# A change to a kernel

A Trainium2 kernel in raw Bass. Each change is traced through the code before it is run; then its result is given, and at the end why.

## The inputs

The reference program's inputs, by name, type and shape:

~~~text
r_items: int32 [2048]
r_users: int32 [2048]
r_history_users: int32 [2048, 100]
L0_rec_item_table: float32 [12500, 128]
L0_rec_user_table: float32 [62500, 128]
L0_rec_W1: float32 [384, 1024]
L0_rec_b1: float32 [1024]
L0_rec_g1: float32 [1024]
L0_rec_be1: float32 [1024]
L0_rec_a1: float32 [1]
L0_rec_W2: float32 [1024, 512]
L0_rec_b2: float32 [512]
L0_rec_g2: float32 [512]
L0_rec_be2: float32 [512]
L0_rec_a2: float32 [1]
L0_rec_W3: float32 [512, 1]
L0_rec_b3: float32 [1]
~~~

## The kernel

This version passes the check below. Parts that the changes do not touch are left out, as marked.

~~~python
from contextlib import ExitStack
import concourse.bass as bass
from concourse import mybir
P = 128
F32 = mybir.dt.float32
I32 = mybir.dt.int32
ALU = mybir.AluOpType
ACT = mybir.ActivationFunctionType
AX_X = mybir.AxisListType.X
GROUP = 4
GROUPS = 4
RING = GROUP * GROUPS
MIN_SLOTS = 20
TOP = 8
END_PARTS = ((0, 2), (2, 1), (3, 1))
OWN_SLOTS = 5
DICE_EPS = 0.001
BN_EPS = 1e-05
CHUNK = 256
FILLERS = (10, 5)
def recommender_kernel(nc, items, users, history, item_table, user_table, W1, b1, g1, be1, a1,
                       W2, b2, g2, be2, a2, W3, b3, out):
    B, HIST = history.shape
    N_ITEM, D = item_table.shape
    N_USER = user_table.shape[0]
    D_IN, D1 = W1.shape
    D2 = W2.shape[1]
    TILES = B // P
    KX, M1, M2 = D_IN // P, D1 // P, D2 // P
    spans = [(0, P), (P, P)] + [(b, CHUNK) for b in range(CHUNK, B, CHUNK)]
    N_SPANS = len(spans)
    NARROW = 2
    DIRECT = 4
    QUARTER = 4 * P
    Z_DVE = 2
    FIRST = 2 * P
    EARLY = 8
    LOW, HIGH = HIST // 2, HIST - MIN_SLOTS
    BINS = HIGH - LOW + 1
    LAST, LAST_ITEM = N_USER - 1, N_ITEM - 1
    SLOTS = TILES * HIST
    COLS = SLOTS + HIST + 2 * RING
    PAIRS = SLOTS // GROUP + TILES + 1
    assert D == P and D_IN == 3 * P and B % CHUNK == 0 and TILES * P == B
    assert CHUNK == 2 * P and N_USER % 2 == 0 and BINS * TILES <= 512 and 2 * TILES * TILES <= 512
    with ExitStack() as ctx:
        def sb(name, shape, dt=F32):
            return ctx.enter_context(nc.sbuf_tensor(name, shape, dt))
        def sem(name):
            return ctx.enter_context(nc.semaphore(name))
        h1 = sb("h1", [P, M1, B])
        w1 = sb("w1", [P, KX, D1])
        w2 = sb("w2", [P, M1, D2])
        wide = sb("wide", [P, 4 * B])
        work = sb("work", [P, 3 * M1 * CHUNK])
        WHOSE, OUT = HIST, HIST + 2
        ROW = HIST + 4
        people = wide[:, 0:TILES * ROW].rearrange("p (t x) -> p t x", x=ROW)
        at = TILES * ROW
        own_rows = [wide[:, at + i * TILES * D:at + (i + 1) * TILES * D].rearrange("p (s d) -> p s d", d=D) for i in range(2)]
        at += 2 * TILES * D
        slot_no = wide[:, at:at + COLS]
        at += COLS
        own_places = [room.rearrange("p (s b) -> p s b", b=P)
                      for room in (wide[:, at:at + OWN_SLOTS * P], work[:, 3 * M1 * CHUNK - OWN_SLOTS * P:3 * M1 * CHUNK])]
        assert at + OWN_SLOTS * P <= 4 * B
        n_idx = TILES * HIST
        assert 2 * M1 == TILES
        places = h1[:, :, B - 2 * P:B].rearrange("p m (j b) -> p m j b", b=P)
        assert n_idx <= B - 2 * P
        hist_raw = h1[:, 0, 0:n_idx].bitcast(I32)
        hist_fix = h1[:, 1, 0:n_idx]
        is_last = h1[:, 2, 0:n_idx]
        hist_low = h1[:, 3, 0:n_idx]
        bin_ranks = h1[:, 4, 0:BINS * TILES]
        slot_part = h1[:, 5, 0:TILES * TILES]
        reached = h1[:, 6, 0:BINS * TILES]
        stream = work[:, 0:COLS].bitcast(I32)
        raw = work[:, COLS:COLS + GROUP * PAIRS]
        score = work[:, COLS + GROUP * PAIRS:COLS + 2 * GROUP * PAIRS]
        assert COLS + 2 * GROUP * PAIRS <= 3 * M1 * CHUNK
        h2 = wide[:, 0:M2 * B].rearrange("p (m b) -> p m b", m=M2)
        dev = [work[:, i * M1 * CHUNK:(i + 1) * M1 * CHUNK] for i in range(3)]
        gate = h1.rearrange("p m b -> p (m b)")[:, 0:TILES * D2].rearrange("p (t f) -> p t f", f=D2)
        zw = h1.rearrange("p m b -> p (m b)")[:, TILES * D2:2 * TILES * D2].rearrange("p (m b) -> p m b", m=M2)
        assert 2 * TILES * D2 <= M1 * B
        back = w1.rearrange("p k n -> p (k n)")[:, 4 * CHUNK:4 * CHUNK + TILES * P].rearrange("p (t b) -> p t b", b=P)
        assert 4 * CHUNK + TILES * P <= KX * D1
        col_tree = w1.rearrange("p k n -> p (k n)")[:, 0:4 * CHUNK]
        ids_raw = sb("ids_raw", [P, 2 * TILES], I32)
        ids_fix = sb("ids_fix", [P, 2 * TILES])
        ids_far = sb("ids_far", [P, 2 * TILES])
        ids_upto = sb("ids_upto", [P, 2 * TILES])
        goes_on = sb("goes_on", [P, 2 * TILES])
        own_sum = sb("own_sum", [P, 2 * TILES])
        own_idx = sb("own_idx", [P, 2 * TILES], I32)
        next_row = sb("next_row", [P, 2, D])
        next_idx = sb("next_idx", [P, 2], I32)
        lasts_row = sb("lasts_row", [P, TILES])
        rank_row = sb("rank_row", [P, TILES])
        rank_sb = sb("rank_sb", [P, TILES])
        more_places = [sb(f"more_places{i}", [P, P]) for i in range(2)]
        own_rank = sb("own_rank", [P, 2, TILES])
        most_f = sb("most_f", [1, 2])
        more = sb("more", [1, 2], I32)
        half_no = sb("half_no", [P, 1])
        last_no = sb("last_no", [P, 1])
        bin_no = sb("bin_no", [P, BINS])
        col_no = sb("col_no", [P, P])
        tile_floor = sb("tile_floor", [P, TILES])
        not_after = sb("not_after", [P, TILES, TILES])
        not_before = sb("not_before", [P, P])
        bin_rows = sb("bin_rows", [P, BINS])
        bin_ends = sb("bin_ends", [P, BINS])
        bin_base = sb("bin_base", [P, BINS])
        whose = sb("whose", [P, TILES, 2])
        fewest = sb("fewest", [P, TILES])
        fewest_no = sb("fewest_no", [P, TILES])
        left = sb("left", [P, TILES])
        slots = sb("slots", [P, TILES])
        tile_slots = sb("tile_slots", [P, TILES], I32)
        ends_f = sb("ends_f", [P, TILES + 1])
        ends = sb("ends", [P, TILES + 1], I32)
        top = sb("top", [P, TOP])
        slot_idx = sb("slot_idx", [P, RING], I32)
        rows = sb("rows", [P, RING, D])
        dev_sq = rows.rearrange("p j d -> p (j d)")
        assert RING * D >= M1 * CHUNK
        prod = sb("prod", [P, GROUP, D])
        scaled = sb("scaled", [P, GROUP, D])
        ranked = sb("ranked", [P, 2, ROW])
        own = sb("own", [P, 2, D])
        last_row = sb("last_row", [P, D])
        last_item = sb("last_item", [P, D])
        last_prod = sb("last_prod", [P, D])
        last_score = sb("last_score", [P, 1])
        last_weight = sb("last_weight", [P, 1])
        last_scaled = sb("last_scaled", [P, D])
        both_T = sb("both_T", [P, 2 * P])
        pooled_T = sb("pooled_T", [P, P])
        ident = sb("ident", [P, P])
        mean_of1 = sb("mean_of1", [P, P])
        ones = sb("ones", [P, P])
        n_par = 3 * M1 + 4 * M2
        par_rows = sb("par_rows", [n_par, P])
        par = sb("par", [P, n_par])
        alphas = sb("alphas", [P, 2])
        rest = sb("rest", [P, 2])
        over = sb("over", [P, 2])
        bias3 = sb("bias3", [P, 1])
        stats1 = sb("stats1", [P, M1, TILES, 6])
        stats2 = sb("stats2", [P, M2, N_SPANS - 1, 6])
        mv = sb("mv", [P, M1, 2])
        mv_end = sb("mv_end", [P, M1, 2])
        bn_v = sb("bn_v", [P, M1])
        bn_s = sb("bn_s", [P, M1])
        bn_r = sb("bn_r", [P, M1])
        bn_m = sb("bn_m", [P, M1])
        scale1 = sb("scale1", [P, M1])
        shift1 = sb("shift1", [P, M1])
        scale2 = sb("scale2", [P, M2])
        shift2 = sb("shift2", [P, M2])
        col_sum = sb("col_sum", [P, CHUNK])
        sq_sum = sb("sq_sum", [P, CHUNK])
        var_eps = sb("var_eps", [P, 1])
        root = [sb(f"root{i}", [P, CHUNK]) for i in range(2)]
        stats3 = sb("stats3", [P, TILES, 6])
        mv3 = sb("mv3", [P, TILES, 2])
        var2 = sb("var2", [P, TILES])
        root2 = sb("root2", [P, TILES])
        inv2 = sb("inv2", [P, TILES])
        guess = sb("guess", [P, TILES - EARLY])
        minus_arg = sb("minus_arg", [P, TILES])
        y_sum = sb("y_sum", [P, TILES])
        root_dry = sb("root_dry", [P, 1])
        at_place = sb("at_place", [P, TILES, TILES])
        y_placed = sb("y_placed", [P, TILES, TILES])
        y_out = sb("y_out", [P, TILES])
        b1c, g1c, be1c = (par[:, i * M1:(i + 1) * M1] for i in range(3))
        b2c, g2c, be2c, w3c = (par[:, 3 * M1 + i * M2:3 * M1 + (i + 1) * M2] for i in range(4))
        ps = ctx.enter_context(nc.psum_tensor("ps", [P, 8, 512], F32))
        most_ps = ps[0:1, 0, 0:2 * P].rearrange("p (i b) -> p i b", b=P)
        bins_ps = ps[:, 2, 0:BINS]
        before_ps = ps[:, 2, 64:64 + BINS]
        ids_neg = ps[:, 1, 0:2 * TILES]
        ids_slot = ps[:, 1, 32:32 + 2 * TILES]
        ids_in = ps[:, 1, 64:64 + 2 * TILES]
        lasts = ps[:, 1, 96:96 + TILES]
        lasts_cut = ps[:, 1, 112:112 + TILES]
        rank = ps[:, 0, 2 * P:2 * P + TILES]
        rank_bins = ps[:, 1, 144:144 + TILES]
        same = ps[:, 1, 256:512].rearrange("p (t u) -> p t u", u=TILES)
        own_slots = [ps[:, 3, i * TILES * TILES:(i + 1) * TILES * TILES].rearrange("p (s t) -> p s t", t=TILES) for i in range(2)]
        hist_sign = [ps[:, 4 + 2 * i:6 + 2 * i, :].rearrange("p a f -> p (a f)")[:, 0:n_idx // 2] for i in range(2)]
        in_bin = ps[:, 4, 0:BINS * TILES].rearrange("p (c t) -> p c t", t=TILES)
        rows_ps = ps[:, 6, 0:ROW]
        own_ps = ps[:, 7, 0:2 * D]
        filler_ps = ps[:, 7, 3 * P:4 * P]
        par_ps = ps[:, 2, 256:256 + n_par]
        pooled_ps = ps[:, 1, 0:P]
        l1_ps = ps[:, 2:4, :].rearrange("p a (m b) -> p (a m) b", b=P)
        user_now = ps[:, 4, 0:D]
        turn_ps = ps[:, 5, 0:2 * P]
        l2_ps = [ps[:, 2 * i:2 * i + 2, :].rearrange("p a (m b) -> p (a m) b", b=CHUNK) for i in range(2)]
        idle_ps = ps[:, 0, 0:P]
        avg_ps = [ps[:, 4 + 3 * i, 0:CHUNK] for i in range(2)]
        inv_ps = [ps[:, 5, i * CHUNK:(i + 1) * CHUNK] for i in range(2)]
        var_ps = ps[:, 6, 0:CHUNK]
        counted_ps = [ps[:, i, :] for i in range(3)]
        turned_ps = [ps[:, 3 + i, :] for i in range(2)]
        y_ps = ps[:, 0, 0:TILES]
        weighted_ps = [ps[:, 5 + i, :] for i in range(3)]
        ids_loaded = sem("ids_loaded")
        hist_loaded = [sem(f"hist_loaded{i}") for i in range(2)]
        par_loaded = sem("par_loaded")
        alphas_loaded = sem("alphas_loaded")
        last_loaded = sem("last_loaded")
        w1_loaded = sem("w1_loaded")
        w2_loaded = sem("w2_loaded")
        consts_made = sem("consts_made")
        prep = sem("prep")
        slots_counted = sem("slots_counted")
        most_turned = sem("most_turned")
        most_ready = sem("most_ready")
        own_found = sem("own_found")
        next_found = [sem(f"next_found{i}") for i in range(2)]
        own_moved = [sem(f"own_moved{i}") for i in range(2)]
        own_landed = [sem(f"own_landed{i}") for i in range(2)]
        own_ranked = sem("own_ranked")
        dried = sem("dried")
        signs_made = sem("signs_made")
        hist_fixed = sem("hist_fixed")
        keys_low = sem("keys_low")
        keys_fixed = sem("keys_fixed")
        flags_set = sem("flags_set")
        bins_counted = sem("bins_counted")
        bins_summed = sem("bins_summed")
        places_found = sem("places_found")
        more_found = [sem(f"more_found{i}") for i in range(2)]
        more_used = [sem(f"more_used{i}") for i in range(2)]
        own_places_found = [sem(f"own_places_found{i}") for i in range(2)]
        whose_kept = sem("whose_kept")
        plan_ready = sem("plan_ready")
        par_turned = sem("par_turned")
        par_ready = sem("par_ready")
        own_placed = [sem(f"own_placed{i}") for i in range(2)]
        rows_placed = sem("rows_placed")
        tile_kept = sem("tile_kept")
        slot_no_made = sem("slot_no_made")
        turned = sem("turned")
        both_kept = sem("both_kept")
        top_found = sem("top_found")
        keys_cut = sem("keys_cut")
        sorted_out = sem("sorted_out")
        idx_ready = sem("idx_ready")
        landed = [sem(f"landed{j}") for j in range(RING)]
        arrived = sem("arrived")
        stream_over = sem("stream_over")
        user_set = sem("user_set")
        item_set = sem("item_set")
        user_kept = sem("user_kept")
        last_dotted = sem("last_dotted")
        last_weighed = sem("last_weighed")
        last_ready = sem("last_ready")
        multiplied = sem("multiplied")
        dotted = sem("dotted")
        scored = sem("scored")
        slot_scaled = sem("slot_scaled")
        rows_free = sem("rows_free")
        end_scaled = sem("end_scaled")
        end_multiplied = sem("end_multiplied")
        end_dotted = sem("end_dotted")
        end_scored = sem("end_scored")
        pair_summed = sem("pair_summed")
        pooled = sem("pooled")
        pooled_kept = sem("pooled_kept")
        l1_done = sem("l1_done")
        l1_kept = sem("l1_kept")
        stats_done = sem("stats_done")
        passed = sem("passed")
        aggregated = [sem(f"aggregated{n}") for n in (1, 2)]
        bn_rooted = [sem(f"bn_rooted{n}") for n in (1, 2)]
        bn_step = [sem(f"bn_step{n}") for n in (1, 2)]
        bn_ready = [sem(f"bn_ready{n}") for n in (1, 2)]
        normed_act = sem("normed_act")
        normed_other = sem("normed_other")
        normed_first = sem("normed_first")
        col_step = sem("col_step")
        col_summed = sem("col_summed")
        avg_ready = sem("avg_ready")
        dev_ready = sem("dev_ready")
        squared = sem("squared")
        sq_step = sem("sq_step")
        sq_summed = sem("sq_summed")
        var_ready = sem("var_ready")
        rooted = sem("rooted")
        inverted = sem("inverted")
        arg_ready = sem("arg_ready")
        gated = sem("gated")
        dice_done = sem("dice_done")
        l2_done = sem("l2_done")
        l2_kept = sem("l2_kept")
        l2_stats_done = sem("l2_stats_done")
        z_normed = sem("z_normed")
        z_first = sem("z_first")
        z_turned = sem("z_turned")
        z_weighted = sem("z_weighted")
        z_for_count = sem("z_for_count")
        z_counted = sem("z_counted")
        zw_pool = sem("zw_pool")
        guessed = sem("guessed")
        var2_ready = sem("var2_ready")
        rooted2 = sem("rooted2")
        inv2_step = sem("inv2_step")
        arg2_ready = sem("arg2_ready")
        gated2 = sem("gated2")
        y_summed = sem("y_summed")
        backs_made = sem("backs_made")
        y_moved = sem("y_moved")
        y_home = sem("y_home")
        y_kept = sem("y_kept")
        stored = sem("stored")
        N_CONSTS = 16
        N_FIRST, N_IDENT = 3, 5
        def hold(eng, semaphore, value):
            if not isinstance(value, int):
                eng.wait_ge(semaphore, value)
                eng.sem_inc(passed, 1)
            elif value > 0:
                eng.wait_ge(semaphore, value)
        def end_of(eng, t):
            return eng.value_load(ends[0:1, t + 1:t + 2], min_val=MIN_SLOTS * (t + 1), max_val=HIST * (t + 1))
        def more_of(eng, i):
            return eng.value_load(more[0:1, i:i + 1], min_val=1, max_val=TILES - OWN_SLOTS)
        def chunk(c):
            return slice(spans[c][0], spans[c][0] + spans[c][1])
        def tiles_of(c):
            return range(spans[c][0] // P, (spans[c][0] + spans[c][1]) // P)
        def dev_of(c):
            return dev[c % 3][:, 0:M1 * spans[c][1]]
        def by_block(flat, m):
            return flat.rearrange("p (m b) -> p m b", m=m)
        def stats_of(c):
            return () if c == 0 else (0, slice(0, CHUNK)) if c == 1 else (c - 1, chunk(c))
        def by_other(c):
            return range(3, M1) if c == 0 else range(0, M1) if c in (2, 4) else range(5, M1) if c == 3 else range(M1 - 2, M1)
        def others(c):
            return sum(len(by_other(x)) for x in range(1, c + 1))
        block = ctx.enter_context(nc.Block())
        @block.sync
# ... lines 351 to 373 left out
        def _(pool):
# ... lines 375 to 385 left out
            nc.gpsimd.memset(ones[:, :], 1.0).then_inc(consts_made, 1)
            nc.gpsimd.iota(bin_no[:, :], [[1, BINS]], base=LOW, channel_multiplier=0,
                           allow_small_or_imprecise_dtypes=True).then_inc(consts_made, 1)
            nc.gpsimd.memset(not_before[:, :], -1.0).then_inc(consts_made, 1)
# ... lines 390 to 405 left out
            def gather_own(i, of, idx):
                nc.gpsimd.indirect_dma_start(of, None, (user_table, item_table)[i],
                                             bass.IndirectOffsetOnAxis(idx, 0)).then_inc(own_landed[i], 16)
# ... lines 409 to 413 left out
            for i in range(2):
                with pool.Fori(0, more_of(pool, i)) as s:
                    hold(pool, own_moved[i], s + 1)
                    nc.gpsimd.tensor_copy(next_idx[:, i:i + 1], own_idx[:, bass.ds(s + (i * TILES + OWN_SLOTS), 1)]).then_inc(next_found[i], 1)
                    hold(pool, next_found[i], s + 1)
                    gather_own(i, next_row[:, i, :], next_idx[:, i:i + 1])
            def gather(q, j):
                s = q * GROUP + j
                nc.gpsimd.indirect_dma_start(rows[:, s, :], None, user_table,
                                             bass.IndirectOffsetOnAxis(slot_idx[:, s:s + 1], 0)).then_inc(landed[s], 16)
            def relay(q, count):
                for j in range(GROUP):
                    pool.wait_ge(landed[q * GROUP + j], count)
                    pool.sem_inc(arrived, 1)
# ... lines 428 to 435 left out
            assert RING == 16
            with pool.Fori(1, rings) as r:
                for q in range(GROUPS):
                    hold(pool, idx_ready, GROUPS * r + (q + 1))
# ... lines 440 to 450 left out
            def normalise(c):
                for k in by_other(c):
                    nc.gpsimd.tensor_scalar(h1[:, k, chunk(c)], h1[:, k, chunk(c)], scale1[:, k:k + 1],
                                            shift1[:, k:k + 1], ALU.mult, ALU.add).then_inc(normed_other, 1)
# ... lines 455 to 477 left out
        def _(dve):
# ... lines 479 to 497 left out
            def find_own(i, c, n, at):
                square = [P, TILES, TILES]
                nc.vector.tensor_tensor(own_slots[i], ids_slot[:, c].unsqueeze(1).to_broadcast(square),
                                        col_no[:, 0:TILES].unsqueeze(2).to_broadcast(square), ALU.is_equal).then_inc(prep, 1)
                dve.wait_ge(prep, at + 1)
                by_slot = slot_part.rearrange("p (s t) -> p s t", t=TILES)
                nc.vector.tensor_tensor(by_slot, own_slots[i], ids_fix[:, c].unsqueeze(1).to_broadcast(square), ALU.mult).then_inc(prep, 1)
                dve.wait_ge(prep, at + 2)
                nc.vector.tensor_reduce(own_sum[:, c], by_slot, AX_X, ALU.add).then_inc(prep, 1)
                dve.wait_ge(prep, at + 3)
                nc.vector.tensor_copy(own_idx[:, c], own_sum[:, c]).then_inc(own_found, 1)
# ... lines 509 to 529 left out
            dve.wait_ge(prep, 20)
            nc.vector.tensor_tensor(in_bin, lasts_cut.unsqueeze(1).to_broadcast([P, BINS, TILES]),
                                    bin_no[:, :].unsqueeze(2).to_broadcast([P, BINS, TILES]), ALU.is_equal).then_inc(prep, 1)
            dve.wait_ge(prep, 21)
            nc.vector.tensor_reduce(bin_rows[:, :], in_bin, AX_X, ALU.add).then_inc(bins_counted, 1)
# ... lines 535 to 542 left out
            dve.wait_ge(bins_summed, 2)
            nc.vector.tensor_tensor_scan(bin_ends[:, :], ones[:, 0:BINS], bins_ps, 0.0, ALU.mult, ALU.add).then_inc(prep, 1)
            dve.wait_ge(prep, 26)
            nc.vector.tensor_tensor(bin_base[:, :], bin_ends[:, :], before_ps, ALU.add).then_inc(prep, 1)
            dve.wait_ge(prep, 27)
            ranks3 = bin_ranks.rearrange("p (t c) -> p t c", c=BINS)
            nc.vector.tensor_tensor(ranks3, in_bin.rearrange("p c t -> p t c"),
                                    bin_base[:, :].unsqueeze(1).to_broadcast([P, TILES, BINS]), ALU.mult).then_inc(prep, 1)
            dve.wait_ge(prep, 28)
            nc.vector.tensor_reduce(rank_bins, ranks3, AX_X, ALU.add).then_inc(prep, 1)
            dve.wait_ge(prep, 29)
            nc.vector.tensor_tensor(rank, rank_bins, rank_row[:, :], ALU.add).then_inc(prep, 1)
            dve.wait_ge(prep, 30)
            def find_places(t, j):
                shape = [P, M1, P]
                nc.vector.scalar_tensor_tensor(places[:, :, j, :],
                                               rank.rearrange("p (m j) -> p m j", j=2)[:, :, j].unsqueeze(2).to_broadcast(shape),
                                               -float(t * P), col_no[:, 0:P].unsqueeze(1).to_broadcast(shape),
                                               ALU.add, ALU.is_equal).then_inc(places_found, 1)
            def find_own_places(i, t):
                shape = [P, OWN_SLOTS, P]
                nc.vector.scalar_tensor_tensor(own_places[i], own_rank[:, i, 0:OWN_SLOTS].unsqueeze(2).to_broadcast(shape),
                                               -float(t * P), col_no[:, 0:P].unsqueeze(1).to_broadcast(shape),
                                               ALU.add, ALU.is_equal).then_inc(own_places_found[i], 1)
                with dve.Fori(0, own_more[i]) as s:
                    hold(dve, more_used[i], own_more[i] * t + s + 1)
                    nc.vector.scalar_tensor_tensor(more_places[i][:, :], own_rank[:, i, bass.ds(s + OWN_SLOTS, 1)].to_broadcast([P, P]),
                                                   -float(t * P), col_no[:, 0:P],
                                                   ALU.add, ALU.is_equal).then_inc(more_found[i], 1)
# ... lines 572 to 581 left out
            def find_top(t, before):
                hold(dve, keys_cut, before)
                nc.vector.max(top[:, :], ranked[:, t % 2, 0:HIST]).then_inc(top_found, 1)
            def hand_top(col, before):
                hold(dve, top_found, before + 1)
                nc.vector.tensor_scalar(stream[:, bass.ds(col, TOP)], top[:, :], -1.0, float(LAST), ALU.mult, ALU.add).then_inc(sorted_out, 1)
            def cut_top(t, before):
                hold(dve, sorted_out, before + 1)
                of = ranked[:, t % 2, 0:HIST]
                nc.vector.match_replace(of, top[:, :], of, 0.0).then_inc(keys_cut, 1)
# ... lines 592 to 604 left out
            dve.wait_ge(prep, 33)
            by_tile = reached.rearrange("p (t c) -> p t c", c=BINS)
            nc.vector.tensor_tensor(by_tile, bin_ends[:, :].unsqueeze(1).to_broadcast([P, TILES, BINS]),
                                    tile_floor[:, :].unsqueeze(2).to_broadcast([P, TILES, BINS]), ALU.is_le).then_inc(prep, 1)
            dve.wait_ge(prep, 34)
            nc.vector.tensor_reduce(fewest[:, :], by_tile, AX_X, ALU.add).then_inc(prep, 1)
# ... lines 611 to 622 left out
            def slots_of(t):
                return dve.value_load(tile_slots[0:1, t:t + 1], min_val=MIN_SLOTS, max_val=HIST)
            def rounds_of(slots):
                return (slots + (TOP - 1)) >> 3
            begin = [0, slots_of(0)]
            first_rounds = rounds_of(begin[1])
            with dve.Fori(RING // TOP, first_rounds) as r:
                find_top(0, r)
                hand_top(r * TOP, r)
# ... lines 632 to 647 left out
            def layer1_stats(t):
                dve.wait_ge(l1_kept, M1 * (t + 1))
                for m in range(M1):
                    nc.vector.bn_stats(stats1[:, m, t, :], h1[:, m, t * P:(t + 1) * P]).then_inc(stats_done, 1)
# ... lines 652 to 672 left out
            def weigh_end(g, t, bound):
                for i, (j, n) in enumerate(END_PARTS):
                    hold(dve, arrived, g * GROUP + (j + n))
                    part = bass.ds(g * GROUP + (t * GROUP + j), n)
                    nc.vector.tensor_tensor(prod[:, j:j + n, :], rows[:, bass.ds((g & (GROUPS - 1)) * GROUP + j, n), :],
                                            user_now.unsqueeze(1).to_broadcast([P, n, D]), ALU.mult).then_inc(end_multiplied, 1)
                    dve.wait_ge(end_multiplied, i + 1)
                    nc.vector.tensor_reduce(raw[:, part], prod[:, j:j + n, :], AX_X, ALU.add).then_inc(end_dotted, 1)
                    dve.wait_ge(end_dotted, i + 1)
                    nc.vector.scalar_tensor_tensor(score[:, part], slot_no[:, bass.ds(g * GROUP + j, n)], bound, raw[:, part],
                                                   ALU.is_lt, ALU.mult).then_inc(end_scored, 1)
            sorted_before = [first_rounds]
            for t in range(TILES):
# ... lines 686 to 718 left out
                def group(r):
                    if isinstance(r, int) and not t:
                        return r
                    return (dve.snap(r + g0) if t else r).with_bounds(max_val=HIST * (t + 1) // GROUP - 1)
                from_begin = ends_f[:, t:t + 1]
                if last:
# ... lines 725 to 733 left out
                    nc.vector.tensor_tensor(means, means, b1c.unsqueeze(2).to_broadcast([P, M1, 2]), ALU.subtract).then_inc(bn_step[0], 1)
                    with dve.Fori(GROUPS, g1 - g0) as r:
                        weigh(group(r), t, ALU.is_ge, from_begin, True)
                else:
# ... lines 738 to 742 left out
                    if t == 0:
                        take_parameters()
                    with dve.Fori(2, rounds) as r:
                        weigh(group(r), t, ALU.is_ge, from_begin, True, r)
                    with dve.Fori(rounds, g1 - g0) as r:
                        weigh(group(r), t, ALU.is_ge, from_begin, True)
                if t + 2 < TILES:
# ... lines 750 to 789 left out
            def center(c):
                w = spans[c][1]
                dve.wait_ge(avg_ready, c + 1)
                if c >= 3:
                    dve.wait_ge(dice_done, 2 * (c - 2))
                nc.vector.tensor_tensor(by_block(dev_of(c), M1), h1[:, :, chunk(c)],
                                        avg_ps[c % 2][:, 0:w].unsqueeze(1).to_broadcast([P, M1, w]),
                                        ALU.subtract).then_inc(dev_ready, 1)
# ... lines 798 to 826 left out
            def invert(c):
                w = spans[c][1]
                dve.wait_ge(rooted, c + 1)
                nc.vector.reciprocal(inv_ps[c % 2][:, 0:w], root[c % 2][:, 0:w]).then_inc(inverted, 1)
            def scale(c):
                w = spans[c][1]
                dve.wait_ge(inverted, c + 1)
                nc.vector.tensor_tensor(by_block(dev_of(c), M1), by_block(dev_of(c), M1),
                                        inv_ps[c % 2][:, 0:w].unsqueeze(1).to_broadcast([P, M1, w]),
                                        ALU.mult).then_inc(arg_ready, 1)
            def mix(c):
                dve.wait_ge(gated, c + 1)
                if c == 0:
                    dve.wait_ge(par_ready, 6)
                for half in (slice(0, 4), slice(4, M1)):
                    nc.vector.scalar_tensor_tensor(h1[:, half, chunk(c)], by_block(dev_of(c), M1)[:, half, :], over[:, 0:1],
                                                   h1[:, half, chunk(c)], ALU.add, ALU.mult).then_inc(dice_done, 1)
            def count_chunk(c):
                at, users_at = stats_of(c)
                dve.wait_ge(l2_kept, M2 * (c + 1))
                for k in range(M2):
                    nc.vector.bn_stats(stats2[:, k, at, :], h2[:, k, users_at]).then_inc(l2_stats_done, 1)
# ... lines 849 to 901 left out
            def count(t):
                dve.wait_ge(z_for_count, t + 1)
                nc.vector.bn_stats(stats3[:, t, :], counted_ps[t % 3]).then_inc(z_counted, 1)
            def aggregate(t):
                dve.wait_ge(z_counted, t + 1)
                nc.vector.bn_aggr(mv3[:, t, :], stats3[:, t, :]).then_inc(bn_step[1], 1)
            def spread(of):
                dve.wait_ge(bn_step[1], M2 + 3 + of.stop)
                nc.vector.tensor_scalar(var2[:, of], mv3[:, of, 1], float(D2), D2 * DICE_EPS,
                                        ALU.mult, ALU.add).then_inc(var2_ready, 1)
            def make_args(of, before):
                dve.wait_ge(inv2_step, before)
                nc.vector.scalar_tensor_tensor(minus_arg[:, of], mv3[:, of, 0], -1.0, inv2[:, of],
                                               ALU.mult, ALU.mult).then_inc(arg2_ready, 1)
            def invert_root(of):
                y, v, x = inv2[:, of], var2[:, of], guess[:, :]
                dve.wait_ge(var2_ready, 2)
                nc.vector.tensor_scalar(y.bitcast(I32), v.bitcast(I32), -0.5, float(0x5f3759df), ALU.mult, ALU.add).then_inc(guessed, 1)
                for i in range(3):
                    dve.wait_ge(guessed, 3 * i + 1)
                    nc.vector.tensor_tensor(x, y, y, ALU.mult).then_inc(guessed, 1)
                    dve.wait_ge(guessed, 3 * i + 2)
                    nc.vector.scalar_tensor_tensor(x, x, -0.5, v, ALU.mult, ALU.mult).then_inc(guessed, 1)
                    dve.wait_ge(guessed, 3 * i + 3)
                    nc.vector.scalar_tensor_tensor(y, x, 1.5, y, ALU.add, ALU.mult).then_inc(guessed if i < 2 else inv2_step, 1)
            def sum_up(t):
                dve.wait_ge(gated2, t + 1)
                dve.wait_ge(z_weighted, t + 1)
                nc.vector.scalar_tensor_tensor(gate[:, t, :], gate[:, t, :], over[:, 1:2], weighted_ps[t % 3],
                                               ALU.add, ALU.mult, accum_out=y_sum[:, t:t + 1]).then_inc(y_summed, 1)
# ... lines 932 to 954 left out
        def _(act):
# ... lines 956 to 973 left out
            def keep_rows(t):
                act.wait_ge(rows_placed, t + 1)
                if t >= 2:
                    act.wait_ge(user_kept, t - 1)
                    act.wait_ge(item_set, t - 1)
                nc.scalar.activation(ranked[:, t % 2, :], rows_ps, ACT.Copy).then_inc(tile_kept, 1)
                nc.scalar.activation(whose[:, t, :], rows_ps[:, WHOSE:WHOSE + 2], ACT.Copy).then_inc(whose_kept, 1)
            keep_rows(0)
            act.wait_ge(most_ready, 1)
            for i in range(2):
                with act.Fori(0, more_of(act, i)) as s:
                    hold(act, own_landed[i], s * 16 + (OWN_SLOTS + 1) * 16)
                    nc.scalar.activation(own_rows[i][:, bass.ds(s + OWN_SLOTS, 1), :], next_row[:, i, :], ACT.Copy).then_inc(own_moved[i], 1)
# ... lines 987 to 990 left out
            def keep_layer1(t, first):
                act.wait_ge(l1_done, 2 * t + first // 4 + 1)
                if t == TILES - 1:
                    act.wait_ge(stats_done, M1 * t + first + 4)
                for m in range(first, first + 4):
                    nc.scalar.activation(h1[:, m, t * P:(t + 1) * P], l1_ps[:, m, :], ACT.Identity,
                                         bias=b1c[:, m:m + 1]).then_inc(l1_kept, 1)
            def scale_rows(g, t, after):
                by_slot = t == TILES - 1 and after is end_scaled
                if not by_slot:
                    hold(act, scored, g + (t + 1))
                for j in range(GROUP):
                    if by_slot:
                        act.wait_ge(end_scored, END_PARTS.index(max(part for part in END_PARTS if part[0] <= j)) + 1)
                    if j == 0:
                        hold(act, pair_summed, g + (t + 1))
                    nc.scalar.activation(scaled[:, j, :], rows[:, bass.ds((g & (GROUPS - 1)) * GROUP + j, 1), :], ACT.Copy,
                                         scale=score[:, bass.ds(g * GROUP + (t * GROUP + j), 1)]).then_inc(
                                             slot_scaled if j < GROUP - 1 else after, 1)
            for t in range(TILES):
# ... lines 1011 to 1017 left out
                for i in range(3):
# ... lines 1019 to 1022 left out
                    elif t:
                        keep_layer1(t - 1, 4 * i - 4)
                with act.Fori(g0 + 3, g1) as g:
                    scale_rows(g, t, rows_free)
                if t + 2 < TILES:
# ... lines 1028 to 1040 left out
            def normalise(c):
                for k in range(M1):
                    if k not in by_other(c):
                        nc.scalar.activation(h1[:, k, chunk(c)], h1[:, k, chunk(c)], ACT.Identity,
                                             bias=shift1[:, k:k + 1], scale=scale1[:, k:k + 1]).then_inc(normed_act, 1)
            def take_root(c):
                w = spans[c][1]
                act.wait_ge(var_ready, c + 1)
                if c >= 2:
                    act.wait_ge(inverted, c - 1)
                nc.scalar.activation(root[c % 2][:, 0:w], var_ps[:, 0:w], ACT.Sqrt, bias=var_eps[:, 0:1]).then_inc(rooted, 1)
            def square(c):
                if c:
                    act.wait_ge(sq_summed, c)
                else:
                    act.wait_ge(stream_over, 1)
                act.wait_ge(dev_ready, c + 1)
                nc.scalar.activation(dev_sq[:, 0:M1 * spans[c][1]], dev_of(c), ACT.Square).then_inc(squared, 1)
            def open_gate(c):
                act.wait_ge(arg_ready, c + 1)
                nc.scalar.activation(dev_of(c), dev_of(c), ACT.Sigmoid).then_inc(gated, 1)
            def keep_layer2(c):
                w = spans[c][1]
                for k in range(M2):
                    act.wait_ge(l2_done, 2 * c + k // 2 + 1)
                    nc.scalar.activation(h2[:, k, chunk(c)], l2_ps[c % 2][:, k, 0:w], ACT.Identity,
                                         bias=b2c[:, k:k + 1], scale=rest[:, 0:1]).then_inc(l2_kept, 1)
            normalise(0)
            normalise(1)
            square(0)
            normalise(3)
            take_root(0)
            square(1)
            open_gate(0)
            take_root(1)
            square(2)
            open_gate(1)
            take_root(2)
            keep_layer2(0)
            open_gate(2)
            for c in range(3, N_SPANS):
                square(c)
                keep_layer2(c - 2)
                take_root(c)
                if c + 2 < N_SPANS:
                    normalise(c + 2)
                open_gate(c)
            keep_layer2(N_SPANS - 2)
            keep_layer2(N_SPANS - 1)
            act.wait_ge(aggregated[1], 1)
            nc.scalar.activation(bn_s[:, 0:M2], bn_v[:, 0:M2], ACT.Sqrt).then_inc(bn_rooted[1], 1)
            act.wait_ge(bn_ready[1], 1)
            def normalise_z(k, of):
                nc.scalar.activation(h2[:, k, of], h2[:, k, of], ACT.Identity, bias=shift2[:, k:k + 1],
                                     scale=scale2[:, k:k + 1]).then_inc(z_normed, 1)
            for k in range(Z_DVE, M2):
                normalise_z(k, slice(0, FIRST))
            for k in range(M2):
                normalise_z(k, slice(FIRST, QUARTER))
            for q in range(1, B // QUARTER):
                for k in range(M2):
                    normalise_z(k, slice(q * QUARTER, (q + 1) * QUARTER))
                if q == B // QUARTER - 2:
                    act.wait_ge(var2_ready, 1)
                    nc.scalar.activation(root2[:, 0:EARLY], var2[:, 0:EARLY], ACT.Sqrt).then_inc(rooted2, 1)
            for t in range(TILES):
                if t == 0 or t == EARLY:
                    act.wait_ge(arg2_ready, 1 if t == 0 else 2)
                act.wait_ge(z_turned, t + 1)
                nc.scalar.activation(gate[:, t, :], turned_ps[t % 2], ACT.Sigmoid, bias=minus_arg[:, t:t + 1],
                                     scale=inv2[:, t:t + 1]).then_inc(gated2, 1)
        @block.tensor
        def _(pe):
            pe.wait_ge(consts_made, N_IDENT)
            pe.wait_ge(slots_counted, 1)
            for i in range(2):
                upto = ids_upto[:, (i + 1) * TILES - 1:(i + 1) * TILES]
                mm = nc.tensor.transpose(most_ps[:, i, :], upto, ident[:, :])
            mm.then_inc(most_turned, 1)
            pe.wait_ge(consts_made, N_CONSTS)
            def warm_up(count):
                for _ in range(count):
                    nc.tensor.matmul(filler_ps, ident[:, :], not_before[:, :], start=True, stop=True)
            pe.wait_ge(hist_fixed, 2)
            warm_up(FILLERS[0])
            pe.wait_ge(bins_counted, 1)
            nc.tensor.matmul(bins_ps, ones[:, :], bin_rows[:, :], start=True, stop=True).then_inc(bins_summed, 1)
            nc.tensor.matmul(before_ps, not_before[:, :], bin_rows[:, :], start=True, stop=True).then_inc(bins_summed, 1)
            warm_up(FILLERS[1])
            def place_keys(t, j):
                pe.wait_ge(places_found, 2 * t + 1 + j)
                if j == 0 and t:
                    pe.wait_ge(tile_kept, t)
                    pe.wait_ge(whose_kept, t)
                for m in range(M1):
                    mm = nc.tensor.matmul(rows_ps, places[:, m, j, :], people[:, 2 * m + j, :],
                                          start=(j == 0 and m == 0), stop=(j == 1 and m == M1 - 1), skip_group_check=True)
                if j == 1:
                    mm.then_inc(rows_placed, 1)
            def place_own(i, t):
                pe.wait_ge(own_places_found[i], t + 1)
                if t == 0:
                    hold(pe, own_moved[i], own_more[i] + 1)
                elif i == 0:
                    pe.wait_ge(user_kept, t)
                    pe.wait_ge(item_set, t)
                of = own_ps[:, i * D:(i + 1) * D]
                def first(s):
                    return nc.tensor.matmul(of, own_places[i][:, s, :], own_rows[i][:, s, :], start=(i == 0 and s == 0),
                                            stop=(i == 1 and s == OWN_SLOTS - 1), skip_group_check=True)
                first(0)
                with pe.Fori(0, own_more[i]) as s:
                    hold(pe, more_found[i], own_more[i] * t + s + 1)
                    nc.tensor.matmul(of, more_places[i][:, :], own_rows[i][:, bass.ds(s + OWN_SLOTS, 1), :], start=False, stop=False,
                                     skip_group_check=True).then_inc(more_used[i], 1)
                for s in range(1, OWN_SLOTS):
                    mm = first(s)
                mm.then_inc(own_placed[i], 1)
            for used in more_used:
                pe.sem_inc(used, 1)
            pe.wait_ge(keys_fixed, 2)
            pe.wait_ge(flags_set, 2)
            place_keys(0, 0)
            place_keys(0, 1)
            own_more = [more_of(pe, i) for i in range(2)]
            place_own(0, 0)
            pe.wait_ge(par_loaded, 16 * 7)
            nc.tensor.transpose(par_ps, par_rows[:, :], ident[0:n_par, 0:n_par]).then_inc(par_turned, 1)
            place_keys(1, 0)
            place_keys(1, 1)
            place_own(1, 0)
            pe.wait_ge(w1_loaded, 16)
            pe.wait_ge(plan_ready, 1)
            begin = [0]
            pe.sem_inc(pair_summed, 1)
            def keep_busy(count):
                for _ in range(count):
                    nc.tensor.matmul(idle_ps, ident[:, :], ident[:, :], start=True, stop=True)
            def layer1_own(t, blocks):
                if blocks.start == 0:
                    pe.wait_ge(both_kept, t + 1)
                if t:
                    pe.wait_ge(l1_kept, M1 * (t - 1) + blocks.stop)
                for m in blocks:
                    for k, of in ((0, P), (2, 0)):
                        nc.tensor.matmul(l1_ps[:, m, :], w1[:, k, m * P:(m + 1) * P], both_T[:, of:of + P],
                                         start=(k == 0 and m == blocks.start), stop=False, skip_group_check=True)
            def layer1_pooled(t):
                pe.wait_ge(pooled_kept, t + 1)
                for m in range(M1):
                    mm = nc.tensor.matmul(l1_ps[:, m, :], w1[:, 1, m * P:(m + 1) * P], pooled_T[:, :],
                                          start=False, stop=True, skip_group_check=True)
                    if m % 4 == 3:
                        mm.then_inc(l1_done, 1)
            def add_rows(g, t, end):
                for j in range(GROUP):
                    if j < GROUP - 1:
                        hold(pe, slot_scaled, g * (GROUP - 1) + (t * (GROUP - 1) + j + 1))
                    elif end:
                        pe.wait_ge(end_scaled, t + 1)
                    else:
                        hold(pe, rows_free, g + 1)
                    mm = nc.tensor.matmul(pooled_ps, scaled[:, j, :], ident[:, :], start=False, stop=False,
                                          skip_group_check=True)
                mm.then_inc(pair_summed, 1)
            for t in range(TILES):
                begin.append(end_of(pe, t))
                g0, g1 = begin[t] >> 2 if t else 0, begin[t + 1] >> 2
                pe.wait_ge(last_ready, t + 1)
                if t:
                    pe.wait_ge(pooled_kept, t)
                nc.tensor.matmul(pooled_ps, last_scaled[:, :], ident[:, :], start=True, stop=False,
                                 skip_group_check=True)
                add_rows(g0, t, False)
                pe.wait_ge(user_kept, t + 1)
                pe.wait_ge(item_set, t + 1)
                if t:
                    pe.wait_ge(both_kept, t)
                nc.tensor.transpose(turn_ps[:, 0:P], own[:, 0, :], ident[:, :])
                nc.tensor.transpose(turn_ps[:, P:2 * P], own[:, 1, :], ident[:, :]).then_inc(turned, 1)
                if t + 1 < TILES:
                    place_own(0, t + 1)
                if t:
                    layer1_pooled(t - 1)
                add_rows(g0 + 1, t, False)
                if t + 1 < TILES:
                    place_own(1, t + 1)
                if t + 2 < TILES:
                    place_keys(t + 2, 0)
                add_rows(g0 + 2, t, False)
                layer1_own(t, range(0, 4))
                add_rows(g0 + 3, t, False)
                layer1_own(t, range(4, M1))
                with pe.Fori(g0 + 4, g1) as g:
                    add_rows(g, t, False)
                if t + 2 < TILES:
                    place_keys(t + 2, 1)
                if t == TILES - 1:
                    keep_busy(8)
                add_rows(g1, t, True)
                pe.wait_ge(pair_summed, g1 + (t + 2))
                pe.sem_inc(pooled, 1)
            layer1_pooled(TILES - 1)
            keep_busy(12)
            pe.wait_ge(w2_loaded, 16)
            pe.wait_ge(slot_no_made, 3)
            pe.wait_ge(l1_kept, M1 * TILES)
            def product(c, o):
                w = spans[c][1]
                if o == 0 and c >= 2:
                    pe.wait_ge(l2_kept, M2 * (c - 1))
                for k in range(M1):
                    if o == 0 and k % 4 == 0:
                        pe.wait_ge(dice_done, 2 * c + k // 4 + 1)
                    mm = nc.tensor.matmul(l2_ps[c % 2][:, o, 0:w], w2[:, k, o * P:(o + 1) * P], h1[:, k, chunk(c)],
                                          start=(k == 0), stop=(k == M1 - 1))
                if o % 2:
                    mm.then_inc(l2_done, 1)
            def average(c, blocks):
                w = spans[c][1]
                if c >= 2:
                    pe.wait_ge(dev_ready, c - 1)
                for k in blocks:
                    if k in by_other(c):
                        pe.wait_ge(normed_other if c else normed_first, (others(c - 1) if c else 0) + k - by_other(c).start + 1)
                    else:
                        pe.wait_ge(normed_act, sum(M1 - len(by_other(x)) for x in range(c)) + k + 1)
                    mm = nc.tensor.matmul(avg_ps[c % 2][:, 0:w], mean_of1[:, :], h1[:, k, chunk(c)],
                                          start=(k == 0), stop=(k == M1 - 1))
                if blocks.stop == M1:
                    mm.then_inc(avg_ready, 1)
            def average_sum(c):
                pe.wait_ge(dev_ready, c - 1)
                pe.wait_ge(col_summed, c - DIRECT + 1)
                nc.tensor.matmul(avg_ps[c % 2][:, 0:spans[c][1]], mean_of1[:, :], col_sum[:, 0:spans[c][1]],
                                 start=True, stop=True).then_inc(avg_ready, 1)
            def variance(c):
                w = spans[c][1]
                if c:
                    pe.wait_ge(rooted, c)
                pe.wait_ge(sq_summed, c + 1)
                nc.tensor.matmul(var_ps[:, 0:w], ones[:, :], sq_sum[:, 0:w], start=True, stop=True).then_inc(var_ready, 1)
            average(0, range(M1))
            average(1, range(M1))
            average(2, range(0, 5))
            variance(0)
            average(2, range(5, M1))
            average(3, range(M1))
            variance(1)
            for o in range(M2):
                product(0, o)
            variance(2)
            for o in range(M2):
                product(1, o)
            for c in range(2, N_SPANS):
                product(c, 0)
                if c + 1 < N_SPANS:
                    variance(c + 1)
                product(c, 1)
                if c + 2 < N_SPANS:
                    average_sum(c + 2)
                product(c, 2)
                product(c, 3)
            def turn_to_count(t):
                if t * P == FIRST:
                    pe.wait_ge(z_normed, 2 * M2 - Z_DVE)
                elif t % (QUARTER // P) == 0:
                    pe.wait_ge(z_normed, (M2 * (t * P // QUARTER + 1) if t else 0) + M2 - Z_DVE)
                if t >= 3:
                    pe.wait_ge(z_counted, t - 2)
                for k in range(M2):
                    mm = nc.tensor.transpose(counted_ps[t % 3][:, k * P:(k + 1) * P], h2[:, k, t * P:(t + 1) * P], ident[:, :])
                mm.then_inc(z_for_count, 1)
            def turn(t):
                if t >= 2:
                    pe.wait_ge(gated2, t - 1)
                for k in range(M2):
                    mm = nc.tensor.transpose(turned_ps[t % 2][:, k * P:(k + 1) * P], h2[:, k, t * P:(t + 1) * P], ident[:, :])
                mm.then_inc(z_turned, 1)
            def turn_weighted(t):
                pe.wait_ge(zw_pool, M2 * (t * P // QUARTER + 1))
                if t >= 3:
                    pe.wait_ge(y_summed, t - 2)
                for k in range(M2):
                    mm = nc.tensor.transpose(weighted_ps[t % 3][:, k * P:(k + 1) * P], zw[:, k, t * P:(t + 1) * P], ident[:, :])
                mm.then_inc(z_weighted, 1)
            HOME = 8
            def move_home(t):
                pe.wait_ge(y_moved, t + 1)
                mm = nc.tensor.matmul(y_ps, back[:, t, :], y_placed[:, t, :], start=(t == 0), stop=(t == TILES - 1),
                                      skip_group_check=True)
                if t == TILES - 1:
                    mm.then_inc(y_home, 1)
            pe.wait_ge(l2_kept, M2 * N_SPANS)
            pe.wait_ge(z_first, Z_DVE)
            for t in range(TILES - 4):
                turn_to_count(t)
            turn(0)
            turn(1)
            for t in range(3):
                turn_weighted(t)
            for t in range(TILES - 4, TILES):
                turn_to_count(t)
            for t in range(2, TILES):
                turn(t)
                if t >= 6:
                    turn_weighted(t - 3)
                if t == HOME:
                    pe.wait_ge(backs_made, 2 * TILES)
                    pe.wait_ge(z_counted, TILES)
                if t >= HOME:
                    move_home(t - HOME)
            for t in range(TILES - 3, TILES):
                turn_weighted(t)
            for t in range(TILES - HOME, TILES):
                move_home(t)
_INS = ['r_items', 'r_users', 'r_history_users', 'L0_rec_item_table', 'L0_rec_user_table', 'L0_rec_W1', 'L0_rec_b1',
        'L0_rec_g1', 'L0_rec_be1', 'L0_rec_a1', 'L0_rec_W2', 'L0_rec_b2', 'L0_rec_g2', 'L0_rec_be2', 'L0_rec_a2',
        'L0_rec_W3', 'L0_rec_b3']
_OUTS = [((2048, 1), 'float32')]
def kernel(**inputs):
    import numpy as _np
    import concourse.bacc as _bacc
    from concourse import mybir as _mybir
    from concourse.bass_utils import run_bass_kernel_spmd as _run
    nc = _bacc.Bacc("TRN2", target_bir_lowering=False, num_devices=1)
    arrays, args = {}, []
    for name in _INS:
        a = _np.ascontiguousarray(inputs[name])
        arrays[f"in_{name}_dram"] = a
        args.append(nc.dram_tensor(f"in_{name}_dram", a.shape, _mybir.dt.from_np(a.dtype), kind="ExternalInput").ap())
    for i, (shape, dtype) in enumerate(_OUTS):
        dt = _mybir.dt.from_np(_np.dtype(dtype))
        args.append(nc.dram_tensor(f"out_{i}_dram", shape, dt, kind="ExternalOutput").ap())
    recommender_kernel(nc, *args)
    r = _run(nc, [arrays], core_ids=[0])
    got = tuple(r.results[0][f"out_{i}_dram"] for i in range(len(_OUTS)))
    return got[0]
~~~

## The check

Each version is built for the chip and then run in the instruction-level simulator with its race detector on. The run must end, and the outputs must be finite and agree with the reference within bounds. A version can fail by a data race, a semaphore race, a deadlock, NaN or inf, wrong values, a read of memory that it has not written, or a refusal by the build. The simulator fills memory that was never written with NaN and refuses most reads of bytes that still belong to an earlier tile.

## Change 1, to the kernel above

~~~diff
--- before.py
+++ after.py
@@ -1203,9 +1203,14 @@
                     mm = nc.tensor.matmul(pooled_ps, scaled[:, j, :], ident[:, :], start=False, stop=False,
                                           skip_group_check=True)
                 mm.then_inc(pair_summed, 1)
+            BETWEEN = 4
+            IN_LOOP = 10
             for t in range(TILES):
                 begin.append(end_of(pe, t))
                 g0, g1 = begin[t] >> 2 if t else 0, begin[t + 1] >> 2
+                if t == 0:
+                    with pe.Fori(0, 10):
+                        keep_busy(4)
                 pe.wait_ge(last_ready, t + 1)
                 if t:
                     pe.wait_ge(pooled_kept, t)
@@ -1229,12 +1234,16 @@
                     place_keys(t + 2, 0)
                 add_rows(g0 + 2, t, False)
                 layer1_own(t, range(0, 4))
+                keep_busy(BETWEEN)
                 add_rows(g0 + 3, t, False)
                 layer1_own(t, range(4, M1))
+                keep_busy(BETWEEN)
                 with pe.Fori(g0 + 4, g1) as g:
                     add_rows(g, t, False)
+                    keep_busy(IN_LOOP)
                 if t + 2 < TILES:
                     place_keys(t + 2, 1)
+                    keep_busy(BETWEEN)
                 if t == TILES - 1:
                     keep_busy(8)
                 add_rows(g1, t, True)
~~~

### Trace

1. Hunks in order.
- Names `BETWEEN = 4` and `IN_LOOP = 10` are added inside the tensor block.
- At `t == 0`, ahead of `pe.wait_ge(last_ready, t + 1)`: `pe.Fori(0, 10)` around `keep_busy(4)`, 40 matmuls.
- `keep_busy(BETWEEN)` follows each half of `layer1_own`, on all 16 tiles.
- `keep_busy(IN_LOOP)` is added in each trip of `pe.Fori(g0 + 4, g1)`.
- `keep_busy(BETWEEN)` follows `place_keys(t + 2, 1)`, for t = 0..13.
- All write `idle_ps = ps[:, 0, 0:P]`: bank 0, columns 0..127, all four quadrants. No semaphore count changes.

2. Operands. `keep_busy` is defined before `layer1_own`, so the name exists. `ident` is fp32 [128,128] in SBUF; PE waited `consts_made` for `N_CONSTS` already. Output is 128 fp32 columns, within one bank. Legal.

3. Does `start=True` break an open accumulation? The Trainium skill's PSUM page says that such a matmul clears the written bits of the whole bank in the quadrants written. The open groups are `pooled_ps` (bank 1), `l1_ps` (banks 2 and 3), `rows_ps` (bank 6) and `own_ps` (bank 7). `rows_ps` is open between `place_keys(t + 2, 0)` and `place_keys(t + 2, 1)`, across the new matmuls, but in bank 6. No group is open in bank 0. Sums survive.

4. Semaphores. `mm.then_inc(pair_summed, 1)` stays on the last matmul of `add_rows`. Take t = 0, g = 4: four waits, four matmuls, one increment of `pair_summed`, then ten idle matmuls without an increment. With g1 trips the counts are as before. The ten matmuls wait for nothing, so they add no cycle. The 40 at the start wait for nothing either. No deadlock.

5. Who else uses bank 0 in this phase? `most_ps` was read long before: `more_of(pe, i)` follows its use. `y_ps`, `l2_ps[0]` and `counted_ps[0]` belong to later phases. The remaining tenant is `rank = ps[:, 0, 2 * P:2 * P + TILES]`: bank 0, columns 256..271, all partitions. DVE writes it once, before `prep` reaches 30. Does it stay live in the tile loop?

6. `find_places(t, j)` takes `rank.rearrange("p (m j) -> p m j", j=2)[:, :, j]` as an input, directly from PSUM; `rank_sb` is not what it names. It increments `places_found`. PE calls `place_keys(t + 2, 0)` and `place_keys(t + 2, 1)` in each tile t = 0..13, each waiting `places_found` for `2 * (t + 2) + 1 + j`. So `find_places` runs for tiles 2..15. `places` holds only j = 0 and 1, a single pair of buffers, so the finds for later tiles must follow use of the earlier ones: they fall inside the stream. The DVE call sites are left out.

7. Can unseen waits order DVE's read against the idle matmuls? Middle tile t = 6: the read for (8, 1) must finish before `place_keys(8, 1)`, which follows the loop. Its buffer is free once `place_keys(7, 1)` finished, in tile 5. To come after all idle writes of the tile 6 loop, DVE would need a PE increment later than the last `keep_busy(IN_LOOP)`; the next PE work is `place_keys(8, 1)`, which waits for that very read. So it cannot come after the last ten.

8. Could it come before? PE's waits in the loop are `slot_scaled` and `rows_free`, passed on from DVE's `scored`. These can order a read placed early in DVE's tile before some later idle matmuls, but then idle matmuls of the preceding positions, such as those after `place_keys(7, 1)` or between the halves, carry no increment that DVE awaits for this purpose. A read placed after DVE's weighing loop runs beside the last trip's idle matmuls, since `add_rows` needs only `scored` of its own group. A narrow hidden ordering would have to separate every one of 14 tiles on both sides; no printed PE wait is added with the matmuls.

9. Do disjoint columns excuse it? The PSUM page states that a TensorE write and a VectorE access to one bank and quadrant collide even at disjoint columns, raising an error. Columns 0..127 and 256..271 share bank 0 in all quadrants. The kernel's old `keep_busy(8)` ran only at `t == TILES - 1`, when `place_keys` for tile 15 had been served in t = 13, so `rank` was dead. That condition is what the new calls drop.

10. The initial 40 matmuls: PE has passed `places_found` for 4, so finds for tiles 0 and 1 are over. The find for (2, 0) may start from then on, its buffer being free after `place_keys(1, 0)`; nothing printed orders it with these matmuls. Same fault, possibly first.

11. Weighing: values, groups, counts and legality hold. The single fault is bank 0 shared by PE's idle writes and DVE's reads of `rank` in tiles 0..13 with no wait between. The forecast is a PSUM bank conflict, reported as a data race; the doubt left lies in DVE's unseen call sites.

Verdict before the run: it fails with a data race (chance of passing: 17 in 100).

### Result

The version failed with a data race.

~~~text
PsumBankConflict: PSUM bank conflict (core 0): DVE READ(ps) and the earlier PE WRITE(ps) both use PSUM bank 0, partitions 0-31, and nothing orders them: the earlier instruction is PE instruction #84 and engine DVE is only synchronized with PE instructions through #64.
Prior Instruction I-14156 :  PE Matmult out=[dt.float32@ps_set:[[4096, 128], [1, 128]]] in=[dt.float32@ident_set:[[128, 128], [1, 128]], dt.float32@ident_set:[[128, 128], [1, 128]]] start_tensor_calc=True stop_tensor_calc=True tile_size=(128, 128) tile_position=(0, 0) 
Current Instruction I-797 : DVE TensorScalarPtr wait:S[rows_placed]>=2 out=[dt.float32@h1_set+1792:[[16384, 128], [2048, 8], [1, 128]]] in=[dt.float32@ps_set+256:[[4096, 128], [2, 8], [0, 128]], -256, dt.float32@col_no_set:[[128, 128], [0, 8], [1, 128]]] op0=AluOpType.add reverse0=False op1=AluOpType.is_equal reverse1=False apply_transpose=False is_tensor_scalar_addr=False is_scalar_tensor_tensor=True is_tensor_tensor_scan=False negate_second_output=False  update:S[places_found]++1
~~~

## Trying a fix

Step 10 found this: I-797, with offset -256 and `rows_placed` >= 2, is `find_places(2, 0)` reading `rank` at `ps` column 256; I-14156 is an `idle_ps` write, likely from the 40. Ordering every find is impractical, so `rank` must leave bank 0; SBUF serves all tiles.

~~~diff
--- before.py
+++ after.py
@@ -188,5 +188,5 @@
         lasts = ps[:, 1, 96:96 + TILES]
         lasts_cut = ps[:, 1, 112:112 + TILES]
-        rank = ps[:, 0, 2 * P:2 * P + TILES]
+        rank = sb("rank_all", [P, TILES])[:, :]
         rank_bins = ps[:, 1, 144:144 + TILES]
         same = ps[:, 1, 256:512].rearrange("p (t u) -> p t u", u=TILES)
~~~

With `rank` in SBUF, no printed bank 0 tenant is live beside the idle matmuls: `most_ps` is dead and the others come later. Every idle matmul stays, and semaphore counts are unchanged. `rank_all` adds 64 bytes per partition, and all its known users may access SBUF. The remaining risks are a left-out reader tied to PSUM and a second bank 0 conflict hidden by the first. Chance of passing: 88 in 100.

The patched version passed the check.

The run confirms that moving `rank` out of PSUM cures the conflict for the whole change together; the patched version was not run on a chip. All idle matmuls stay, no order is added, and 64 bytes per partition are given up. "`rank` must leave bank 0" is too strong: added waits could order the reads too. That the write is one of the 40, and that left-out users of `rank` accept SBUF, were guesses; the passing run bears out the second.

## Why change 1 failed

The deciding rule, in the message and on the Trainium skill's PSUM page, is that two engines may not use one bank and quadrant unordered, disjoint columns included. On the chip the run's result would be harmed if they overlap: `PSUM_COLLISION`, and the colliding reader mostly gets wrong data.

Before the change the read was safe because the first `keep_busy(8)` stood at `t == TILES - 1`, after the last `find_places` had been consumed.

The trace in hindsight. Steps 5, 6 and 9 decided it, and they hold. Step 10 named the pair that likely came first as only possible. Step 4 miscounts in passing: at t = 0 `pe.Fori(g0 + 4, g1)` makes g1 - 4 trips, not `g1`; its conclusion that the semaphore counts are unchanged holds.

Step 7's conclusion rests on the printed PE lines. Step 8 rested on left-out DVE call sites: its claim that the preceding idle matmuls carry no increment that DVE awaits is not shown, since a later PE increment, such as the next `pair_summed`, comes after them in PE's order and could serve. The message settles the doubt only for `find_places(2, 0)`. Whether the later idle matmuls, `BETWEEN` and `IN_LOOP`, conflict too was not run separately.

To carry over. When idle matmuls are added to a phase, list every view of their PSUM bank, in the quadrants that they write, that another engine still reads or writes there, at other columns too, and find the wait or chain of waits that orders each.
